# A change to a kernel

A Trainium2 kernel in Tile. Each change is traced through the code before it is run; then its result is given, and at the end why.

## The inputs

From the reference program:

~~~python
kernel_name = 'mk_gnn_resnorm_d1_gnn_r8_7450f4'
_drawn_inputs = setup_inputs
def setup_inputs(seed: int=0):
    np.random.seed(seed)
    _w = jnp.asarray
    def _rec_inputs():
        import jax
        import jax.numpy as jnp
        _gk = jax.random.key(seed)
        x = -0.0002117 + 1 * jax.random.normal(jax.random.fold_in(_gk, 1), (12500, 256), jnp.float32)
        src = jax.random.randint(jax.random.fold_in(_gk, 2), (200000,), 0, 12500, jnp.int32)
        dst = jnp.minimum((12500 * jax.random.uniform(jax.random.fold_in(_gk, 3), (200000,)) ** 2.0).astype(jnp.int32), 99999)
        _o = jnp.argsort(dst, stable=True)
        src = src[_o]
        dst = dst[_o]
        return (x, src, dst)
    x, src, dst = _rec_inputs()
    def _L0_gnn_setup():
        import jax, jax.numpy as jnp
        import numpy as np
        N_NODES = 12500
        N_EDGES = 200000
        D_FEAT = 256
        HIDDEN = 256
        OUT = 256
        def _glorot(key, shape):
            fan_in, fan_out = shape
            lim = np.sqrt(6.0 / (fan_in + fan_out))
            return jax.random.uniform(key, shape, jnp.float32, -lim, lim)
        def _sage_conv(x, src, dst, W_l, b_l, W_r):
            msgs = x[src]
            agg = jax.ops.segment_sum(msgs, dst, num_segments=N_NODES)
            deg = jax.ops.segment_sum(jnp.ones((src.shape[0],), x.dtype), dst, num_segments=N_NODES)
            mean = agg / jnp.maximum(deg, 1.0)[:, None]
            return mean @ W_l + b_l + x @ W_r
        key = jax.random.key(seed)
        ks = jax.random.split(key, 8)
        x = jax.random.normal(ks[0], (N_NODES, D_FEAT), jnp.float32)
        edge_index = jax.random.randint(ks[1], (2, N_EDGES), 0, N_NODES, jnp.int64)
        return {'x': x, 'edge_index': edge_index, 'W1_l': _glorot(ks[2], (D_FEAT, HIDDEN)), 'b1': jnp.zeros((HIDDEN,), jnp.float32), 'W1_r': _glorot(ks[3], (D_FEAT, HIDDEN)), 'W2_l': _glorot(ks[4], (HIDDEN, HIDDEN)), 'b2': jnp.zeros((HIDDEN,), jnp.float32), 'W2_r': _glorot(ks[5], (HIDDEN, HIDDEN)), 'W3': _glorot(ks[6], (HIDDEN, OUT)), 'b3': jnp.zeros((OUT,), jnp.float32)}
    _L0_gnn_all = _L0_gnn_setup()
    _L0_gnn_in = {k: v for k, v in _L0_gnn_all.items() if k in ('W1_l', 'b1', 'W1_r', 'W2_l', 'b2', 'W2_r', 'W3', 'b3')}
    del _L0_gnn_all
    return {'x': x, 'src': src, 'dst': dst, 'L0_gnn_W1_l': _L0_gnn_in['W1_l'], 'L0_gnn_b1': _L0_gnn_in['b1'], 'L0_gnn_W1_r': _L0_gnn_in['W1_r'], 'L0_gnn_W2_l': _L0_gnn_in['W2_l'], 'L0_gnn_b2': _L0_gnn_in['b2'], 'L0_gnn_W2_r': _L0_gnn_in['W2_r'], 'L0_gnn_W3': _L0_gnn_in['W3'], 'L0_gnn_b3': _L0_gnn_in['b3']}
def setup_inputs(seed=0):
    import zlib
    import numpy as np
    out = dict(_drawn_inputs(seed))
    spreads = {'L0_gnn_b1': (0.0, 0.1), 'L0_gnn_b2': (0.0, 0.1), 'L0_gnn_b3': (0.0, 0.1)}
    factors = {}
    for name, (base, spread) in spreads.items():
        noise = np.random.default_rng([zlib.crc32(name.encode()), seed]).standard_normal(out[name].shape)
        drawn = base * np.exp(spread * noise) if base else spread * noise
        out[name] = jnp.asarray(drawn.astype(out[name].dtype))
    for name, factor in factors.items():
        out[name] = (out[name] * factor).astype(out[name].dtype)
    return out
~~~

## The kernel

This version passes the check below. Parts that the changes do not touch are left out, as marked.

~~~python
from contextlib import ExitStack
from itertools import chain, islice
import concourse.bass as bass
import concourse.tile as tile
from concourse import mybir
from concourse._compat import with_exitstack
F32 = mybir.dt.float32
F32R = mybir.dt.float32r
F16 = mybir.dt.float16
BF16 = mybir.dt.bfloat16
I32 = mybir.dt.int32
U16 = mybir.dt.uint16
U8 = mybir.dt.uint8
AF = mybir.ActivationFunctionType
OP = mybir.AluOpType
PSUM = bass.MemoryType.PSUM
DRAM = bass.MemoryType.DRAM
DVE = mybir.EngineType.DVE
# ... lines 19 to 21 left out
IN_ORDER = mybir.DependencyInfo(mybir.DependencyClass.NoSync, mybir.DependencyReason.DATA)
LANDED = mybir.DependencyInfo(mybir.DependencyClass.Sync, mybir.DependencyReason.DATA)
P = 128
LN_EPS = 1e-5
def kernel_body(tc, x, src, dst, w1l, b1, w1r, w2l, b2, w2r, w3, b3, out):
    args = (x, src, dst, w1l, b1, w1r, w2l, b2, w2r, w3, b3, out)
    with tc.tile_pool(name="flag", bufs=1) as pool:
# ... lines 29 to 52 left out
):
# ... lines 54 to 56 left out
    NB = -(-N // P)
    NC = D // P
    FIELDS, DIGIT = 4, 4
    NP = -(-NB // FIELDS)
    G, W = 4, 32
    NT = -(-E // P)
# ... lines 63 to 68 left out
    assert D % P == 0 and E % 2 == 0 and G * W == P and NB % 2 == 0
    def slack(t):
        return [by for since, by in SLACKS if since <= t][-1]
# ... lines 72 to 76 left out
    COUNTED = [(0, 512), (512, 1024), (1024, 1536), (1536, 2048), (2048, 2560)]
    HOT1, HOT2, N1 = 2560, 2560, 5
    NCG = len(COUNTED)
    def before_node(n, step):
        return max(t for t in range(0, NT, step) if t == 0 or at_most(t) < n)
    lows = [before_node(n0, G) for n0, _ in COUNTED]
    highs = [min(t for t in range(0, NT, G) if at_least(t) >= n1) for _, n1 in COUNTED]
    FROM1, FROM2 = before_node(HOT1, 2 * G), before_node(HOT2, 2 * G)
    NONE1, NONE2 = before_node(HOT1, G), before_node(HOT2, G)
    HT = highs[-1]
    HC = -(-HT // P)
    FIRST = P
    ROOMS = [5, 5, 7, 7] + [5] * 5 + [7] * 5 + [9] * 5 + [10] * 4
    WIDEST = max(ROOMS)
    assert HT <= 32 * len(ROOMS) and lows[1] >= FIRST
    def room(t):
        return ROOMS[t // 32]
    C0 = FROM1 // P
    MIXED2 = (FROM2, FROM2 + -(-(highs[-1] - FROM2) // (2 * G)) * 2 * G)
# ... lines 96 to 99 left out
    assert MIXED2[1] <= PAIRS
    LAST, SOON = 2, 4 * G
    LATE0 = (NB - LAST) * P
    assert FROM2 + SOON <= MIXED2[1] and groups[first2 + 1] == (FROM2 + 2 * G, 2)
# ... lines 104 to 108 left out
    h2_d = dram.tile([P, NB, 2, D], F32, name="h2_d")
    xw_d = dram.tile([P, NB, D], F32, name="xw_d")
    CW = DN + WIDEST
    count_d = dram.tile([P, NP, DN], U16, name="count_d")
    counted_only = ExitStack()
    ctx.enter_context(counted_only)
    count_tables = counted_only.enter_context(tc.tile_pool(name="count_tables", bufs=1, side="right"))
    src_t = consts.tile([P, (CH - C0) * P], I32, name="src_t")
    lo_t = consts.tile([P, (CH - C0) * P], BF16, name="lo_t")
    lo_t2 = consts.tile([P, MIXED2[1] - MIXED2[0]], BF16, name="lo_t2")
    lo2 = consts.tile([P, len(groups)], F32, name="lo2")
# ... lines 120 to 134 stand in the diff
    lanes_4 = count_tables.tile([P, P, G], BF16, name="lanes_4")
# ... lines 136 to 142 stand in the diff
    found = consts.tile([P, 2 * FIELDS], F32, name="found")
    hist = consts.tile([P, HC, WIDEST], BF16, name="hist")
    start = consts.tile([P, HC], F32, name="start")
    TESTS = 16
    bad = consts.tile([P, TESTS], F32, name="bad")
    nc.vector.memset(bad, 0.0)
    n_tests = 0
    def test(p=P, p0=0):
        nonlocal n_tests
        n_tests += 1
        assert n_tests <= TESTS
        return bad[p0:p0 + p, n_tests - 1:n_tests]
    early = ctx.enter_context(tc.tile_pool(name="early", bufs=1))
    chosen_pool = ctx.enter_context(tc.tile_pool(name="chosen", bufs=1))
# ... lines 157 to 165 left out
    offs, at = [], 0
    for g, n in enumerate(tiles_of):
        if g == N1:
            at = 0
        offs.append(spare[32:33, at:at + n].bitcast(I32) if g < N1 else lists[32:33, at:at + n])
        at += n
    assert sum(tiles_of[:N1]) <= RN + P
# ... lines 173 to 179 left out
    class Values:
        def __init__(self, row, i0, engine, top):
            self.row, self.i0, self.engine, self.top, self.have = row, i0, engine, top, {}
        def at(self, i):
            if i not in self.have:
                a = i - self.i0
                n = min(REGS, self.row.shape[1] - a)
                _, v = nc.values_load_multi_w_load_instructions(
                    self.row[0:1, a:a + n], engines=[self.engine], min_val=0, max_val=self.top,
                    skip_runtime_bounds_check_because="it is clamped where it is made")
                self.have = {i + k: v[k] for k in range(n)}
            return self.have[i]
    def select(g, r, second):
        t0, n = groups[g]
        lo, since = (lo_t2, MIXED2[0]) if second and t0 < MIXED2[1] else (lo_t, C0 * P)
        if second and t0 < FROM2 + SOON:
            lo, since = soon_lo, FROM2
        a = t0 - since + r
        one = chosen_pool.tile([P, G, W], F32, name="one", bufs=AHEAD + 2)
        nc.vector.tensor_tensor(
            one, lo[:, a:a + n * (G - 1) + 1:n].unsqueeze(2).to_broadcast([P, G, W]),
            lane_b[:, :W].unsqueeze(1).to_broadcast([P, G, W]), op=OP.is_equal)
# ... lines 202 to 209 left out
    AHEAD = 2
    class Gathers:
# ... lines 212 to 221 left out
        def step(self):
            before = self.last
# ... lines 224 to 226 left out
        def gathered(self, i):
            (gr, r), g = self.rounds[i], got[i % NGOT]
            t0, n = groups[gr]
            landing, at = [], {}
# ... lines 231 to 244 left out
            one, two = self.chosen.pop(i)
            if r == 0 and self.second:
                if self.halves is None:
# ... lines 248 to 252 left out
            if self.second and t0 < FROM2 + SOON and r == n - 1:
                for i in range(LAST):
                    for k in range(n):
                        for j in reversed(range(G)):
                            t = t0 + j * n + k
                            if t in self.some:
                                nc.tensor.matmul(part_ps[j * W:(j + 1) * W, :width], lhsT=missed[t][:, i],
                                                 rhs=last_h[i], start=False, stop=False)
            for j in reversed(range(G)):
                row = at.get(j, max(at))
                strip = nc.tensor.matmul(part_ps[j * W:(j + 1) * W, :width], lhsT=one[:, j],
                                         rhs=g[:, row, DW - width:], start=r == 0, stop=r == n - 1)
                for name in landing:
                    tc.add_manual_dep(strip.ins, name, LANDED, reason="rows of the other strips")
                landing = []
            strips.append(strip.ins.name)
# ... lines 269 to 271 left out
            nc.scalar.copy(some[:, :width], part_ps[:, :width])
            return gr, some, two
        def summed(self, gr, some, two, done):
# ... lines 275 to 279 left out
            n0 = self.at.at(gr)
            own = sums[:, :, bass.ds(n0, P)]
            if self.width > D:
                heads = [t.bitcast(BF16).rearrange("p (n h) -> p n h", h=2)[:, :, 1] for t in (some[:, :P], two)]
                nc.tensor.matmul(sum_ps[:, NC], lhsT=heads[0], rhs=heads[1], start=True, stop=True)
                deg = degs[:, bass.ds(n0, P)]
                adds.append(nc.vector.tensor_add(deg, deg, sum_ps[0:1, NC]).ins)
            assert min(at_most(groups[gr][0]), N) + P <= P * (
                RB + min(b for b in range(self.hot // P, NB + 1) if b not in done))
            adds.append(nc.vector.tensor_add(own, own, sum_ps[:, :NC]).ins)
    zero = consts.tile([P, 1], F32, name="zero")
    zeros = zero.unsqueeze(2).to_broadcast([P, NC, P])
    eps = consts.tile([P, 1], F32, name="eps")
    keep = ctx.enter_context(tc.tile_pool(name="keep", bufs=1))
    split = keep.tile([P, 2, 2, D], F32, name="split")
    assert NP * CW % 2 == 0 and len(COUNTED) == 5
    counts_flat = [keep.tile([P, 2 * NP * CW], U16, name=f"counts{i}") for i in range(2)]
    counts = [t[:, i * NP * CW:(i + 1) * NP * CW].rearrange("p (b d) -> p b d", b=NP)
              for t in counts_flat for i in range(2)]
    HELD = [counts[3], counts[2], counts[1], counts[0], counts[0]]
    EARLY_SPLITS = (5, 5, 5, 5)
# ... lines 301 to 307 stand in the diff
    dense_pool = ctx.enter_context(tc.tile_pool(name="dense_ps", bufs=1, space=PSUM))
    block_pool = None
    MOST, MOST_LATE = 4, 4
    HALF = {3: {1: 0, 2: 1}, 6: {1: 0, 2: 0, 3: 1, 4: 1, 5: 0}}
    GAP = {3: {1: 2, 2: 1}, 6: {1: 2, 2: 1, 3: 4, 4: 3, 5: 1}}
    SUMS = {3: 2, 6: 3}
    HELD_UP = {3: (2,), 6: (2, 3, 5)}
    BESIDE = 0.92
    ROUND, GROUP, DEGREE = (0.73, 0.24, 0.0), (0.46, 0.64, 0.37), (0.15, 0.23, 0.0)
    upto = {}
    given, out_of = set(), []
    load = [0.0, 0.0, 0.0]
    def layer(gathers, block, n_pieces, dense, room_for, left, late=iter(())):
# ... lines 321 to 334 left out
        def begin():
# ... lines 336 to 340 left out
            if waiting:
                b, *of = waiting.pop(0)
            elif tail and early < min(begun + 2, NB):
                b, of, early = early, [], early + 1
            else:
                return
            p = block(b, *of)
            next(p)
            queue.append([b, p, n_pieces - 1, turn + 1])
# ... lines 350 to 370 left out
        def summed(before):
# ... lines 372 to 376 left out
            while begun < left_after(before[0]):
                upto[begun] = len(adds)
                if begun >= early:
                    waiting.append((begun,))
# ... lines 381 to 400 left out
        for i in range(i0, n - left):
            before = gathers.step()
# ... lines 403 to 413 left out
        for i in range(n - left, n + 1):
            settled_before = set(upto)
            if i < n - 3:
                before = gathers.step()
# ... lines 418 to 441 left out
    def opened(words):
# ... lines 443 to 448 left out
        shift, word = words
# ... lines 450 to 455 left out
    def freed(load, n):
        if len(used) >= n and used[-n] < len(strips):
            tc.add_manual_dep(load.ins, strips[used[-n]], LANDED, reason="products done")
    PAIRS_IN, WIDE = 3, 4
    def loaded(b, back, table):
# ... lines 461 to 463 left out
        if table is h2_d:
            tc.add_manual_dep(load.ins, rows_after, LANDED, reason="the first layer's last gathers")
        return rows
    AHEAD_OF = set()
    def splitting():
# ... lines 469 to 503 left out
        ps, last = None, None
        for i in range(len(order)):
# ... lines 506 to 508 left out
            for v in range(2):
                x_t = transposed(raw[i][:, v, 1], turned(), "own_t")
                yield COST_TURN
                if last:
                    yield multiplied(*last)
                last = i, v, x_t
        yield multiplied(*last)
    def held(g):
        t = None
        def of(b):
# ... lines 519 to 523 left out
        return of
    def widened(b, counted, seen):
        wide = wide_pool.tile([P, DN], F32, name="wide", bufs=WIDE)
        if seen is None:
            nc.scalar.copy(wide.bitcast(F32R), counted)
# ... lines 529 to 532 left out
    def products(n0, counts_of, table, into, seen=None):
        ps = [pool.tile([P, DN], F32, name=name)
              for pool, name in ((dense_pool, "dense_ps"), (beside_pool, "beside_ps"))]
        rows, wide = {}, {}
        for b in range(0, NB, 2):
# ... lines 538 to 543 left out
            for u in (b, b + 1):
# ... lines 545 to 549 left out
                used.append(len(strips))
                yield COST_PRODUCT
        assert all(b in given for b in out_of)
        out_of[:] = range(n0 // P, (n0 + DN) // P)
        for i, t in enumerate(into):
            for c in range(NC):
                nc.scalar.copy(t[:, c], ps[c][:, i * 256:(i + 1) * 256])
            for j in range(256 // P):
                yield n0 // P + i * (256 // P) + j, t[:, :, j * P:(j + 1) * P]
    def count(g, to):
        lo_g = lows[g]
        off_near = Values(offs[g], lo_g, DVE, NEAR - room(FIRST - 1))
        off_act = Values(offs[g], lo_g, ACT, COUNTED[g][1] - COUNTED[g][0])
        n_pick = 0
        ahead, made, copies = {}, {}, []
        if lo_g < FIRST:
# ... lines 566 to 619 stand in the diff
                    yield 0.0, 0.0, 0.6
    def degrees(blocks):
        ps = beside_pool.tile([P, DN], F32, name="beside_ps")
        for b in range(blocks):
            n0 = b * P
            chunks = [c for c in range(HC) if at_most((c + 1) * P) + WIDEST > n0 and at_least(c * P) <= n0 + P]
            for c in chunks:
                begins = work.tile([P, P + WIDEST], BF16, name="begins")
                nc.vector.tensor_scalar(begins, steps[:, :P + WIDEST], start[:, c:c + 1], float(WIDEST - n0),
                                        op0=OP.subtract, op1=OP.is_equal)
                for k in range(WIDEST):
                    nc.tensor.matmul(ps[:, b:b + 1], lhsT=begins[:, WIDEST - k:WIDEST - k + P],
                                     rhs=hist[:, c, k:k + 1], start=c == chunks[0] and k == 0,
                                     stop=c == chunks[-1] and k == WIDEST - 1)
                yield COST_DEGREES
        deg = work.tile([P, blocks], F32, name="d_deg", bufs=1)
        nc.vector.tensor_scalar(deg, ps[:, :blocks], 1.0, None, op0=OP.max)
        nc.vector.reciprocal(rdeg[:, :blocks], deg)
# ... lines 638 to 649 stand in the diff
            p = min(left, key=lambda p: p[2] / p[1])
            cost = next(p[0], None)
            if cost is None:
                left.remove(p)
            else:
                p[2] += max(cost)
                yield cost
    def moved(out, in_):
        for b0 in range(0, NP, PART):
            nc.sync.dma_start(out[:, b0:b0 + PART], in_[:, b0:b0 + PART])
            yield COST_REST
    def dense(waiting, made):
        ready = []
        for p in made:
            if isinstance(p[0], float):
                yield p
            else:
                ready.append(p)
        waiting.extend(ready)
    def counting(*gs):
# ... lines 670 to 672 left out
        return one_by_one(), sum(max(count_cost(t)) for g in gs for t in range(lows[g], highs[g]))
    def moving(out, in_):
        return moved(out, in_), NP // PART * max(COST_REST)
    def passed(waiting, g, table, into, seen=None):
        return dense(waiting, products(COUNTED[g][0], held(g), table, into, seen)), NB * max(COST_PRODUCT)
    def late_rows():
        nonlocal soon_src
        assert SOON <= HOT1 // P
        soon_src = work.tile([P, SOON], I32, name="soon_src", tag="d_deg", bufs=1)
        soon_key = work.tile([P, SOON], F32, name="soon_key", tag="begins")
        soon_far = work.tile([P, SOON], F32, name="soon_far", tag="begins")
        e = FROM2 - C0 * P
        nc.vector.tensor_copy(soon_key, src_t[:, e:e + SOON])
        nc.vector.tensor_scalar(soon_src, soon_key, float(LATE0 - 1), None, op0=OP.min)
        nc.vector.tensor_scalar(soon_key, soon_key, -float(LATE0), None, op0=OP.add)
        nc.vector.tensor_scalar(soon_far, soon_key, 0.0, 1000.0, op0=OP.is_ge, op1=OP.mult)
        nc.vector.tensor_tensor(soon_lo, soon_far, lo_t2[:, :SOON], op=OP.add)
        yield COST_REST
        ps = [count_pool.tile([P, 512], F32, name="count_ps") for _ in range(LAST)]
        live = range(NONE2, FROM2 + SOON)
        for t in live[::2]:
            c = t - FROM2
            from_last = work.tile([P, 2, LAST * P], BF16, name="from_last", tag="low")
# ... lines 696 to 702 stand in the diff
                for i in range(LAST):
                    at = (t + k - live.start) * W
                    nc.tensor.matmul(ps[i][:, at:at + W], lhsT=from_last[:, k, i * P:(i + 1) * P], rhs=to[:, k],
                                     start=True, stop=True)
            yield 0.3, 0.9, 0.0
        for i in range(LAST):
            part = work.tile([P, len(live), W], BF16, name="missed", tag="x_sb")
            nc.scalar.copy(part, ps[i][:, :len(live) * W].rearrange("p (t w) -> p t w", w=W))
            missed[i] = part
        yield 0.0, 0.0, 0.9
    def stages_1(waiting):
# ... lines 714 to 718 left out
        rows_pool = layer_1.enter_context(tc.tile_pool(name="rows_1", bufs=1))
        wide_pool = rows_pool
        into = [rows_pool.tile([P, NC, 256], F32, name=f"sums_{i}", bufs=1) for i in range(2)]
        counted = chain(*(count(g, HELD[g]) for g in (2, 1, 0)))
        cost = sum(counting(g)[1] for g in (2, 1, 0)) / 3
        steps_of = sum(highs[g] - lows[g] for g in (2, 1, 0)) // 3
        assert highs[2] - lows[2] < steps_of and highs[1] - lows[1] < steps_of
        yield [passed(waiting, 3, x2_d, into), (chain(late_rows(), islice(counted, steps_of)), cost + 7.0),
               moving(count_d, HELD[3][:, :, :DN])]
        yield [passed(waiting, 2, x2_d, into), (islice(counted, steps_of), cost)]
        yield [passed(waiting, 1, x2_d, into), (counted, cost)]
        yield [passed(waiting, 0, x2_d, into), counting(4)]
        yield [passed(waiting, 4, x2_d, into)]
    def stages_2(waiting):
        into = sums_a, sums_b
        HELD[3] = HELD[0]
        for g in (0, 4, 2, 1, 3):
            yield [passed(waiting, g, h2_d, into, seen[:, :, g])] + (
                [moving(HELD[3][:, :, :DN], count_d)] if g == 4 else [])
    def all_found():
        sums_of = work.tile([P, FIELDS], F32, name="sums_of", bufs=1)
        nc.vector.tensor_reduce(found[:, FIELDS:], seen.rearrange("p k g b -> p k (g b)"),
                                axis=mybir.AxisListType.X, op=OP.add)
        ps = block_bank()
# ... lines 743 to 745 left out
        n_bad = work.tile([1, 1], F32, name="n_bad", bufs=1)
        nc.vector.tensor_reduce(n_bad, sums_of[0:1], axis=mybir.AxisListType.X, op=OP.add)
        nc.vector.tensor_scalar(flag, n_bad, n_unfit, 1.0, op0=OP.add, op1=OP.min)
# ... lines 749 to 754 left out
    def load_rows(table, n_rows, b, name, tag=None, pool=None):
        t = (pool or work).tile([P, D], F32, name=name, tag=tag or name)
# ... lines 757 to 761 left out
    def transposed(t, ps, name, tag=None, relu=False):
# ... lines 763 to 778 left out
    def settled(op, since):
        for add in adds[since:]:
            tc.declare_no_dep(op.ins, add, reason="these sums are of later blocks")
        tc.add_manual_dep(op.ins, adds[since - 1].name, LANDED, reason="the block's sums")
    def sage(b, agg, since, wl, own):
        ps = block_bank()
# ... lines 785 to 803 left out
    def first_block(b, agg=None):
        assert b in AHEAD_OF
# ... lines 806 to 808 left out
        deg_row, since = None, None
        yield 0.0, 0.0, 0.0
        def summed(ps):
# ... lines 812 to 814 left out
            since = upto[b]
# ... lines 816 to 843 left out
    def last_block(b, agg=None):
        h_sb = load_rows(h_d, NB * P, b, "h_sb", pool=h_pool)
        of_ring = agg is None
        since = None
# ... lines 848 to 850 left out
        ps = block_bank()
# ... lines 852 to 856 left out
        if of_ring:
            overlap(b, False)
            agg, _ = ring(b)
            since = upto[b]
# ... lines 861 to 886 left out
        def tile(self, shape, dtype, name):
            n = 1
            for s in shape[1:]:
                n *= s
            size = n * (2 if dtype in (BF16, F16, U16) else 4)
            a, self.at = self.at, -(-(self.at + size) // 32) * 32
            assert self.at <= 2 * NP * CW * 2, (name, self.at)
            t = self.flat[:shape[0], a // 2:(a + size) // 2]
            t = t if dtype == U16 else t.bitcast(dtype)
            if len(shape) == 3:
                t = t.rearrange("p (a b) -> p a b", a=shape[1])
            return t
    soon_done, later_on = Area(counts_flat[0]), Area(counts_flat[1])
# ... lines 900 to 932 left out
    with nc.allow_non_contiguous_dma(reason="one edge of each tile"):
# ... lines 934 to 964 left out
    part = soon_done.tile([P, 1], I32, name="part")
    nc.gpsimd.iota(part, pattern=[[1, 1]], base=0, channel_multiplier=1)
# ... lines 967 to 976 left out
    def columns(t, cs, to, name, t0=0, a=None, b=None, bank=None, narrow=True):
        a, b = cs[0] * P if a is None else a, cs[1] * P if b is None else b
        for c0 in range(cs[0], cs[1], 4):
            n = min(4, cs[1] - c0)
            if bank is None:
                ps = su_ps.tile([P, 4, P], F32, name=name + "_ps", tag="col")
            else:
                ps = bank()
            for c in range(n):
                nc.tensor.transpose(ps[:, c], t[:, c0 - t0 + c], ident)
            i, j = max(a, c0 * P), min(b, (c0 + n) * P)
            own, flat = to[:, i - a:j - a], ps.rearrange("p c l -> p (c l)")[:, i - c0 * P:j - c0 * P]
            if narrow:
                nc.vector.tensor_scalar(own, flat, -2000.0, 32000.0, op0=OP.max, op1=OP.min)
            else:
                nc.scalar.copy(own, flat)
# ... lines 993 to 1012 left out
    def others(cs, hot, to, name, a=None, b=None, bank=None):
        c0, c1 = cs
# ... lines 1015 to 1031 left out
    nc.vector.tensor_scalar(q_ge, q_f, 0.0, None, op0=OP.is_ge)
    nc.vector.scalar_tensor_tensor(sel, q_f, float(W), q_ge, op0=OP.is_lt, op1=OP.mult)
    sel0 = soon_done.tile([1, P], F32, name="sel0")
    nc.vector.memset(sel0, -1.0)
    after = mixed_pool.tile([P, 4, P], F32, name="after", tag="mixed").rearrange("p a l -> p (a l)")[:, :len(groups)]
    nc.tensor.matmul(after, lhsT=sel, rhs=firsts, start=True, stop=False)
    nc.tensor.matmul(after, lhsT=sel0, rhs=firsts[0:1], start=False, stop=True)
    within = soon_done.tile([P, 1], I32, name="within")
    nc.vector.tensor_scalar(within, part, W - 1, None, op0=OP.bitwise_and)
    within_f = soon_done.tile([P, 1], F32, name="within_f")
    nc.vector.tensor_copy(within_f, within)
    first_tables = nc.vector.tensor_scalar(lo2, after, within_f, None, op0=OP.add)
    nc.vector.memset(ones, 1.0)
    nc.scalar.copy(sums.rearrange("p c n -> p (c n)"), zero.to_broadcast([P, NC * (RN + P)]))
    nc.scalar.copy(spare, zero.to_broadcast([P, RN + P]))
    in_order.close()
    def later(op):
        tc.add_manual_dep(op.ins, first_tables.ins.name, LANDED, reason="the first gathers' tables")
# ... lines 1050 to 1053 left out
    def some_split(n):
        nonlocal n_split
        for _ in range(n):
            n_split += next(splitter, None) is not None
    def early_round():
        before = gathers_1.step()
        if before:
            gathers_1.summed(*before, set())
    early_round()
    some_split(EARLY_SPLITS[0])
    later(nc.vector.tensor_copy(steps, steps_f))
    later(nc.vector.tensor_copy(lanes_4, lane.unsqueeze(2).to_broadcast([P, P, G])))
    bits = soon_done.tile([P, HC, P], I32, name="bits")
    low = soon_done.tile([P, HC, P], F32, name="low")
    later(nc.vector.tensor_scalar(bits, src_i[:, :HC], P - 1, None, op0=OP.bitwise_and))
    nc.vector.tensor_copy(low, bits)
    columns(low, (0, HC), low_t, "low", 0, 0, HT, narrow=False)
    early_round()
    some_split(EARLY_SPLITS[1])
    high = soon_done.tile([P, HC, P], F32, name="high")
    bits = soon_done.tile([P, HC, P], I32, name="bits2")
    nc.vector.tensor_scalar(bits, src_i[:, :HC], 8, 1, op0=OP.arith_shift_right, op1=OP.bitwise_and)
    nc.vector.tensor_scalar(high, bits, 15.0, 1.0, op0=OP.mult, op1=OP.add)
    nc.vector.tensor_scalar(bits, src_i[:, :HC], 7, 1, op0=OP.arith_shift_right, op1=OP.bitwise_and)
    nc.vector.tensor_scalar(low, bits, 255.0, 1.0, op0=OP.mult, op1=OP.add)
# ... lines 1079 to 1085 stand in the diff
    nc.vector.tensor_copy(high, bits)
    later(nc.vector.tensor_copy(start[:, 0:1], fours_i))
    nc.vector.tensor_copy(start[:, 1:], first[:, 1:HC])
    f1 = later_on.tile([1, HC * P], F32, name="f1")
    later(nc.vector.tensor_copy(f1, f1_i))
    off_f = later_on.tile([1, HC * P], F32, name="off_f")
    ends_of = later_on.tile([P, 2, HC], F32, name="ends_of")
    nc.vector.tensor_copy(ends_of[:, 0], start)
    later(nc.vector.tensor_copy(ends_of[:, 1], nxt_i[:, :HC, P - 1]))
    all_keys = later_on.tile([P, HC, P], F32, name="all_keys")
    nc.vector.scalar_tensor_tensor(all_keys, dst_f[:, :HC], float(NP), high, op0=OP.mult, op1=OP.add)
# ... lines 1097 to 1102 stand in the diff
        ats.reverse()
        at = ats[0]
# ... lines 1105 to 1115 stand in the diff
        nc.vector.tensor_scalar(offs[g], of, -float(COUNTED[g][0]), None, op0=OP.add)
        if lows[g] < FIRST:
            nc.vector.tensor_scalar(offs[g][:, :FIRST - lows[g]], of[:, :FIRST - lows[g]],
                                    float(int(at_most(FIRST))), None, op0=OP.min)
    tables_of(3)
    early_round()
    some_split(EARLY_SPLITS[3])
    setup_ps.close()
    def count_bank():
        return count_pool.tile([P, 512], F32, name="count_ps").rearrange("p (a l) -> p a l", l=P)
    def testing():
        for g in (2, 1, 0, *range(4, NCG)):
            tables_of(g, count_bank)
            yield 0.7, 3.0, 1.2
        others((MIXED2[0] // P, -(-MIXED2[1] // P)), HOT2, lo_t2, "lo2", *MIXED2, bank=count_bank)
        yield 0.5, 1.5, 0.0
        for k in range(FIELDS):
            within = scr[:, :HC]
            nc.vector.tensor_scalar(within, dst_f[:, :HC], float(HOT2), None, op0=OP.is_lt)
            nc.vector.scalar_tensor_tensor(within, unit_r, float((1, 256, 16, 4096)[k]), within, op0=OP.is_equal,
                                           op1=OP.mult, accum_out=found[:, k:k + 1])
        yield 0.0, 5.0, 0.0
        nxt_f = nxt_i.bitcast(F32)
        later(nc.vector.tensor_copy(nxt_f, nxt_i))
        nc.vector.scalar_tensor_tensor(scr, dst_f, 0.0, nxt_f, op0=OP.add, op1=OP.is_gt,
                                       accum_out=test())
        yield 0.0, 2.9, 0.0
        nc.vector.tensor_scalar(nxt_f, dst_f, float(N), None, op0=OP.is_lt)
        nc.vector.scalar_tensor_tensor(scr[:, C0:], rel[:, C0:], float(W), nxt_f[:, C0:], op0=OP.is_ge,
                                       op1=OP.mult, accum_out=test())
        yield 0.0, 2.4, 0.0
        scr2 = later_on.tile([P, len(groups)], F32, name="scr2")
        nc.vector.tensor_scalar(scr2, lo2, float(P), 0.0, op0=OP.is_ge, op1=OP.add,
                                accum_out=test())
        law, scr4 = (later_on.tile([1, NG], F32, name=name) for name in ("law", "scr4"))
        for sign in (-1, 1):
            for since, by in SLACKS:
                c = -(-since // G)
                later(nc.vector.tensor_scalar(law[:, c:], fours[:, c:], float(G) / NT,
                                              float(sign * by) / NT, op0=OP.mult, op1=OP.add))
            nc.vector.tensor_scalar(law, law, 0.0, None, op0=OP.max)
            nc.vector.tensor_tensor(law, law, law, op=OP.mult)
            nc.vector.tensor_scalar(scr4, f4[0:1], -float(sign), None, op0=OP.add)
            nc.vector.scalar_tensor_tensor(scr4, law, float(N), scr4, op0=OP.mult,
                                           op1=OP.is_gt if sign < 0 else OP.is_lt,
                                           accum_out=test(1))
            yield 0.0, 2.5, 0.0
        roomy = later_on.tile([P, HC], F32, name="roomy")
        nc.vector.memset(roomy, float(FAR))
        for t in range(0, HT, 32):
            n = min(32, HT - t)
            nc.vector.memset(roomy[t % P:t % P + n, t // P:t // P + 1], float(room(t)))
        yield 0.0, 2.2, 0.0
        nc.vector.tensor_tensor(rel[:, :HC], dst_f[:, :HC],
                                start.unsqueeze(2).to_broadcast([P, HC, P]), op=OP.subtract)
        nc.vector.scalar_tensor_tensor(scr[:, :HC], rel[:, :HC], 0.0,
                                       roomy.unsqueeze(2).to_broadcast([P, HC, P]),
                                       op0=OP.add, op1=OP.is_ge, accum_out=test())
# ... lines 1174 to 1197 left out
    with ExitStack() as layer_1:
        count_pool = layer_1.enter_context(tc.tile_pool(name="count_ps", bufs=3, space=PSUM))
# ... lines 1200 to 1205 left out
    rows_pool = ctx.enter_context(tc.tile_pool(name="rows_2", bufs=1))
# ... lines 1207 to 1229 left out
    for late in loads:
        tc.add_manual_dep(late.ins, gathers_2.landing[0], LANDED, reason="the first gathers")
# ... lines 1232 to 1248 left out
):
# ... lines 1250 to 1252 left out
    NB = -(-N // P)
    NC = D // P
    EP = max(p for p in range(1, P + 1) if E % p == 0)
    EC = E // EP
    NT = (E + NB * (P - 1)) // P
    NCHUNK = next(c for c in (4, 2, 1) if EC % c == 0)
    CW = EC // NCHUNK
# ... lines 1260 to 1290 left out
    with nc.allow_non_contiguous_dma(reason="a bias, one element per partition"):
# ... lines 1292 to 1294 left out
    def after(later, earlier, reason):
        tc.add_manual_dep(later.ins, earlier.ins.name, mybir.DependencyInfo(
            mybir.DependencyClass.Sync, mybir.DependencyReason.DATA), reason=reason)
    with tc.tile_pool(name="sort", bufs=1) as sort, \
            tc.tile_pool(name="scan", bufs=3) as scan, \
            tc.tile_pool(name="sort_ps", bufs=1, space=PSUM) as sort_ps:
# ... lines 1301 to 1319 left out
        before = sort.tile([P, P], F32, name="before")
        nc.vector.tensor_scalar(before, diff, 0.0, None, op0=OP.is_gt)
# ... lines 1322 to 1333 left out
        counts = sort_ps.tile([EP, NB], F32, name="counts")
        nc.tensor.matmul(counts, lhsT=ones[:EP, :EP], rhs=hist, start=True, stop=True)
# ... lines 1336 to 1344 left out
        last = sort.tile([EP, NB], F32, name="last")
# ... lines 1346 to 1368 left out
        for c in range(NCHUNK):
            c0 = c * CW
# ... lines 1371 to 1407 left out
    keep = ctx.enter_context(tc.tile_pool(name="keep", bufs=1))
# ... lines 1409 to 1417 left out
    work = ctx.enter_context(tc.tile_pool(name="work", bufs=2))
    hot = ctx.enter_context(tc.tile_pool(name="hot", bufs=4))
# ... lines 1420 to 1423 left out
    def aggregate(table, width):
        at = []
        for t in range(NT):
            if t % REGS == 0:
                n = min(REGS, NT - t)
                _, at = nc.values_load_multi_w_load_instructions(
# ... lines 1430 to 1435 left out
            one = hot.tile([P, P], F32, name="one")
            nc.vector.tensor_scalar(one, lane, lo_f[:, t:t + 1], None, op0=OP.is_equal)
            ps = agg_ps.tile([P, D + 1], F32, name="ps")
# ... lines 1439 to 1453 left out
        ps = tr_ps.tile([P, NC, 2, P], F32, name=name + "_ps", tag="tr")
# ... lines 1455 to 1493 left out
        ps = mm_ps.tile([P, NC, 2 * P], F32, name="h2_ps")
# ... lines 1495 to 1530 left out
def kernel(**inputs):
# ... lines 1532 to 1538 left out
    for name in _INS:
        a = _np.ascontiguousarray(inputs[name])
        arrays[f"in_{name}_dram"] = a
        args.append(nc.dram_tensor(f"in_{name}_dram", a.shape, _mybir.dt.from_np(a.dtype), kind="ExternalInput").ap())
    shape = inputs["x"].shape
    args.append(nc.dram_tensor("out_0_dram", shape, _mybir.dt.float32, kind="ExternalOutput").ap())
# ... lines 1545 to 1548 left out
~~~

## The check

Each version is built for the chip and then run in the instruction-level simulator with its race detector on. The run must end, and the outputs must be finite and agree with the reference within bounds. A version can fail by a data race, a semaphore race, a deadlock, NaN or inf, wrong values, a read of memory that it has not written, or a refusal by the build. The simulator fills memory that was never written with NaN and refuses most reads of bytes that still belong to an earlier tile. Tile gives a tile its slot at its first write; tiles of one tag take their slots in the order in which the code first writes them, while other ready work may be reordered; a deadlock over slots is found when the kernel is built.

## Change 1, to the kernel above

~~~diff
--- before.py
+++ after.py
@@ -120,15 +120,12 @@
     low_t = count_tables.tile([P, HT], BF16, name="low_t")
     spans = [(lows[g] // P, -(-highs[g] // P)) for g in range(NCG)]
     tiles_of = [highs[g] - lows[g] for g in range(NCG)]
-    after_from = [max(t, FIRST - G) for t in lows]
     def by_group(widths, dtype, name):
         t = count_tables.tile([P, sum(widths)], dtype, name=name)
         return t, [t[:, sum(widths[:i]):sum(widths[:i + 1])] for i in range(len(widths))]
     tables, key_t = by_group(tiles_of, F32, "tables")
     unit_t = count_tables.tile([P, HT], F32, name="unit_t")
-    unit_b = count_tables.tile([P, HT], BF16, name="unit_b")
-    _, after_t = by_group([highs[g] - after_from[g] for g in range(NCG)], BF16, "afters")
-    assert all(t % G == 0 for t in (*lows, *highs, *after_from))
+    assert all(t % G == 0 for t in (*lows, *highs))
     ident = consts.tile([P, P], F32, name="ident")
     LW = 130
     lanes_5 = consts.tile([P, 5, LW // 5 + 2], F16, name="lanes_5")
@@ -136,7 +133,7 @@
     PART = 5
     assert NP % PART == 0
     lane_b = consts.tile([P, P], BF16, name="lane_b")
-    SW = max(WIDEST * NP, P + WIDEST, LAST * P)
+    SW = max((WIDEST + 1) * NP, P + WIDEST, LAST * P)
     steps = count_tables.tile([P, SW], F16, name="steps")
     assert WIDEST * NP <= DN
     ones = consts.tile([P, 1], F32, name="ones")
@@ -301,7 +298,7 @@
     NEAR = int(at_most(FIRST)) + room(FIRST - 1)
     assert CW % 2 == 0 and 3 * NEAR <= CW
     near = counts_flat[1].bitcast(F32)[:, NP * CW // 2:].rearrange("p (b d) -> p b d", b=NP)[:, :, CW // 2 - NEAR:]
-    picks = [keep.tile([P, WIDEST * NP], BF16, name=f"pick{i}") for i in range(3)]
+    picks = [keep.tile([P, (WIDEST + 1) * NP], BF16, name=f"pick{i}") for i in range(4)]
     work = ctx.enter_context(tc.tile_pool(name="work", bufs=2))
     split_only = ExitStack()
     raw_pool = split_only.enter_context(tc.tile_pool(name="raw", bufs=1, side="right"))
@@ -566,54 +563,59 @@
             for b in range(0, NP, PART):
                 nc.scalar.copy(near[:, b:b + PART, :NEAR], zero.unsqueeze(2).to_broadcast([P, PART, NEAR]))
                 yield COST_REST
-        def zero_one(keys, n, name):
-            t = work.tile([P, n, G], BF16, name=name)
-            nc.vector.tensor_tensor(t, lanes_4[:, :n], keys.unsqueeze(1).to_broadcast([P, n, G]),
-                                    op=OP.is_equal)
-            return t
+        def columns_of(t):
+            return (room(t) + (t >= FIRST - 1)) * NP
         def pick(t):
             nonlocal n_pick
-            w, j, a = room(t), t % G, t - after_from[g]
+            n, j = columns_of(t), t % G
             i = n_pick % len(picks)
             r = picks[i]
             n_pick += 1
-            nc.vector.tensor_scalar(r[:, :w * NP], steps[:, :w * NP], key_t[g][:, t - lo_g:t - lo_g + 1],
+            nc.vector.tensor_scalar(r[:, :n], steps[:, :n], key_t[g][:, t - lo_g:t - lo_g + 1],
                                     unit_t[:, t:t + 1], op0=OP.is_equal, op1=OP.mult)
             if j == 0:
-                made["low"] = zero_one(low_t[:, t:t + G], P, "low")
-                if a >= 0:
-                    aft = zero_one(after_t[g][:, a:a + G], NP, "aft")
-                    nc.vector.tensor_tensor(aft, aft, unit_b[:, t:t + G].unsqueeze(1).to_broadcast([P, NP, G]),
-                                            op=OP.mult)
-                    made["aft"] = aft
-            return r, made["low"][:, :, j], made["aft"][:, :, j] if a >= 0 else None
-        before = None
+                low = made["low"] = work.tile([P, P, G], BF16, name="low")
+                nc.vector.tensor_tensor(low, lanes_4, low_t[:, t:t + G].unsqueeze(1).to_broadcast([P, P, G]),
+                                        op=OP.is_equal)
+            return r, made["low"][:, :, j]
+        before, held_in, taken = None, [], 0
         for t in range(lo_g, highs[g]):
             for u in (t, t + 1):
                 if u < highs[g] and u not in ahead:
                     ahead[u] = pick(u)
-            r, s, aft = ahead.pop(t)
-            w = room(t)
-            j, n_in = (t % G, G) if t < FIRST else (0, 1)
-            if j == 0:
-                ps = count_pool.tile([P, 512], F32, name="count_ps")
-            alone = t < FIRST or before is None
-            if not alone:
-                nc.tensor.matmul(ps[:, :NP], lhsT=before[0], rhs=before[1], start=True, stop=False,
-                                 skip_group_check=True)
-            nc.tensor.matmul(ps[:, :w * NP], lhsT=s, rhs=r[:, :w * NP], start=j == 0 and alone,
-                             stop=j == n_in - 1, skip_group_check=not alone)
-            of = ps[:, :w * NP].rearrange("p (d s) -> p s d", s=NP)
+            r, s = ahead.pop(t)
+            n = room(t) * NP
             if t < FIRST:
-                if j == n_in - 1:
-                    into = near[:, :, bass.ds(off_near.at(t - j), w)]
-                    nc.vector.tensor_tensor(into, into, of, op=OP.add)
+                j = t % G
+                if j == 0:
+                    ps = count_pool.tile([P, 512], F32, name="count_ps")
+                nc.tensor.matmul(ps[:, :n], lhsT=s, rhs=r[:, :n], start=j == 0, stop=j == G - 1)
+                if j == G - 1:
+                    into = near[:, :, bass.ds(off_near.at(t - j), room(t))]
+                    nc.vector.tensor_tensor(into, into, ps[:, :n].rearrange("p (d s) -> p s d", s=NP), op=OP.add)
             else:
-                copies.append(nc.scalar.copy(to[:, :, bass.ds(off_act.at(t), w)], of).ins)
-                if len(copies) > 1:
-                    tc.add_manual_dep(copies[-1], copies[-2].name, IN_ORDER, reason="later nodes' counts come last")
+                if not held_in:
+                    ps, taken = count_pool.tile([P, 512], F32, name="count_ps"), 0
+                    if before is not None:
+                        nc.tensor.matmul(ps[:, :NP], lhsT=before[0], rhs=before[1], start=True, stop=False,
+                                         skip_group_check=True)
+                held_in.append((t, taken))
+                last = t + 1 == highs[g] or len(held_in) == TOGETHER or taken + n + room(t + 1) * NP > 512
+                nc.tensor.matmul(ps[:, taken:taken + n + (0 if last else NP)], lhsT=s,
+                                 rhs=r[:, :n + (0 if last else NP)], start=taken == 0 and before is None,
+                                 stop=last, skip_group_check=True)
+                taken += n
+                if last:
+                    for u, a in held_in:
+                        of = ps[:, a:a + room(u) * NP].rearrange("p (d s) -> p s d", s=NP)
+                        copies.append(nc.scalar.copy(to[:, :, bass.ds(off_act.at(u), room(u))], of).ins)
+                        if len(copies) > 1:
+                            tc.add_manual_dep(copies[-1], copies[-2].name, IN_ORDER,
+                                              reason="later nodes' counts come last")
+                    held_in = []
             yield count_cost(t)
-            before = s, aft
+            if t >= FIRST - 1:
+                before = s, r[:, n:n + NP]
             if t == FIRST - 1:
                 for b in range(0, NP, PART):
                     nc.scalar.copy(to[:, b:b + PART, :NEAR], near[:, b:b + PART, :NEAR])
@@ -638,12 +640,13 @@
     COST_DEGREES, COST_REST, COST_SPLIT = (0.5, 0.25, 0.0), (0.0, 0.0, 0.3), (0.95, 1.25, 0.7)
     COST_TURN, COST_AHEAD = (0.5, 0.0, 0.37), (0.95, 0.0, 0.0)
     COST_PRODUCT = (1.0, 0.2, 0.62)
+    TOGETHER = 2
     def count_cost(t):
         n = room(t) * NP
         on_dve = 0.34 + 0.00026 * n
         if t < FIRST:
             return n / 2350, on_dve + (0.5 if t % G == G - 1 else 0.0), 0.0
-        return n / 2350 + 0.06, on_dve + 0.1, 0.24 + 0.00094 * n
+        return (n + NP / 2) / 2350 + 0.03, on_dve, 0.24 + 0.00094 * n
     def mixed(*parts):
         left = [[what, whole, 0.0] for what, whole in parts]
         while left:
@@ -696,7 +699,7 @@
             for k in range(2):
                 nc.vector.tensor_scalar(from_last[:, k], steps[:, :LAST * P], soon_key[:, c + k:c + k + 1], None,
                                         op0=OP.is_equal)
-            to = work.tile([P, 2, W], BF16, name="to", tag="aft")
+            to = work.tile([P, 2, W], BF16, name="to")
             nc.vector.tensor_tensor(to, lo_t2[:, c:c + 2].unsqueeze(2).to_broadcast([P, 2, W]),
                                     lane_b[:, :W].unsqueeze(1).to_broadcast([P, 2, W]), op=OP.is_equal)
             for k in range(2):
@@ -1079,7 +1082,6 @@
     unit_r = later_on.tile([P, HC, P], F32, name="unit_r")
     nc.vector.tensor_tensor(unit_r, low, high, op=OP.mult)
     columns(unit_r, (0, HC), unit_t, "unit", 0, 0, HT, narrow=False)
-    nc.vector.tensor_copy(unit_b, unit_t)
     early_round()
     some_split(EARLY_SPLITS[2])
     nc.vector.tensor_scalar(bits, src_i[:, :HC], 9, None, op0=OP.arith_shift_right)
@@ -1097,6 +1099,16 @@
     most_c = max(b - a for a, b in spans)
     ats = [later_on.tile([P, 2, HC], F32, name=f"at{i}") for i in range(2)]
     keys = [later_on.tile([P, most_c, P], F32, name=f"key{i}") for i in range(2)]
+    rooms = later_on.tile([P, HC], F32, name="rooms")
+    nc.vector.memset(rooms, 0.0)
+    for t in range(FIRST, HT, 32):
+        n = min(32, HT - t)
+        nc.vector.memset(rooms[t % P:t % P + n, t // P:t // P + 1], float(room(t) * NP))
+    is_last = later_on.tile([P, 1], F32, name="is_last")
+    nc.vector.tensor_copy(is_last, part)
+    nc.vector.tensor_scalar(rooms[:, 0:1], is_last, float(FIRST - 1), float(room(FIRST - 1) * NP),
+                            op0=OP.is_ge, op1=OP.mult)
+    shifted = later_on.tile([P, 1, HC], F32, name="shifted").rearrange("p one c -> p (one c)")
     def tables_of(g, bank=None):
         c0, c1 = spans[g]
         n = c1 - c0
@@ -1105,11 +1117,20 @@
         nc.vector.tensor_scalar(at[:, :, :n], ends_of[:, :, c0:c1], float(COUNTED[g][0]),
                                 float(COUNTED[g][1]), op0=OP.max, op1=OP.min)
         nc.vector.tensor_scalar(at[:, :, :n], at[:, :, :n], float(NP), None, op0=OP.mult)
-        for i, (to, name, since) in enumerate(((key_t[g], "key", lows[g]), (after_t[g], "aft", after_from[g]))):
-            key = keys[i]
-            nc.vector.tensor_tensor(key[:, :n], all_keys[:, c0:c1],
+        key, aft = keys
+        for i in range(2):
+            nc.vector.tensor_tensor(keys[i][:, :n], all_keys[:, c0:c1],
                                     at[:, i, :n].unsqueeze(2).to_broadcast([P, n, P]), op=OP.subtract)
-            columns(key, (c0, c1), to, name, c0, since, highs[g], bank=bank, narrow=False)
+        shift = shifted[:, :n]
+        nc.vector.tensor_tensor(shift, at[:, 0, :n], at[:, 1, :n], op=OP.subtract)
+        nc.vector.tensor_tensor(shift, shift, rooms[:, c0:c1], op=OP.add)
+        if c0 == 0:
+            nc.vector.scalar_tensor_tensor(shift[:, 0:1], rooms[:, 0:1], 0.0, shift[:, 0:1], op0=OP.is_gt,
+                                           op1=OP.mult)
+        nc.vector.scalar_tensor_tensor(aft[:, :n], aft[:, :n], 0.0, shift.unsqueeze(2).to_broadcast([P, n, P]),
+                                       op0=OP.is_ge, op1=OP.mult)
+        nc.vector.tensor_tensor(key[:, :n], key[:, :n], aft[:, :n], op=OP.add)
+        columns(key, (c0, c1), key_t[g], "key", c0, lows[g], highs[g], bank=bank, narrow=False)
         of = off_f[:, lows[g]:highs[g]]
         nc.vector.tensor_scalar(of, f1[:, lows[g]:highs[g]], float(COUNTED[g][0]), float(COUNTED[g][1]),
                                 op0=OP.max, op1=OP.min)
~~~

### Trace

1. Hunks in order.
- Tables: `after_from`, `unit_b` and `after_t` go; the assert shrinks.
- `SW` becomes `max((WIDEST + 1) * NP, ...)`, so `steps` widens.
- `picks`: four tiles of `(WIDEST + 1) * NP` columns instead of three of `WIDEST * NP`.
- `count`: carries come from extra columns of `r`; up to two tiles share one `count_ps` bank; copies are delayed.
- `TOGETHER = 2`; a new cost.
- `late_rows`: `to` has its own tag.
- `unit_b`'s fill goes.
- Setup: `rooms`, `is_last`, `shifted` in `later_on`; `tables_of` merges the two keys.

2. Numbers: N = 12500, NB = 98, NP = 25, WIDEST = 10, HC at most 6. `SW` = max(275, 138, 256) = 275, formerly 256. Values to 274 are exact in fp16. `steps` is filled by `tensor_copy(steps, steps_f)`; the declaration of `steps_f` is left out, and nothing printed gives it a width other than `SW`. `begins` and `from_last` read only the first 138 and 256 columns.

3. Does the merged key equal the old carry key? `key = all_keys - at0`, `aft = all_keys - at1`, both times NP. Where `aft >= 0`, `key` gains `at0 - at1 + rooms`, giving `aft + room * NP`. An edge whose node is the next tile's first node therefore lands in columns `room*NP .. room*NP+24`. Others gain 0. Keys stay below 2^24, so fp32 is exact.

4. Is the own window now short of that node? Yes, its own column gets nothing from moved edges. The next tile's window begins at that node, receives the carry in columns 0..24, and its copy comes later and overwrites. The old window also had that column overwritten, so the final count is the same. Could a node cover a whole middle tile and lose a carry? At t = 128 the node is near 84, with about 97 edges on average, less than a tile; denser nodes are in t < FIRST. The old code likewise carried one tile only.

5. Early tiles. For chunk 0, `rooms[:, 0:1]` is `(part >= 127) * 175`, so only tile 127 has a nonzero room; the `is_gt` line zeroes `shift` for tiles 0..126. Tile 127's `at0` is its four-tile start, which cancels in the sum. `columns_of(127)` = 8 * 25 = 200, so its carry columns 175..199 are made; tile 126 makes 175. The `near` add takes 175 columns only. Its copy into `to` is traced before tile 128's copy overwrites the carried node.

6. Last tiles of a group. When next start is at least n1, `at1` is n1*NP, and moved edges go to offset 512 or beyond. `CW` is 522 and rooms are at most 10, so 512 + 10 stays inside. The tile at `highs - 1` writes no carry because `last` is true. `room(t + 1)` is evaluated only after `t + 1 == highs[g]` is false, so no index beyond `ROOMS`.

7. One PSUM bank, two tiles. At t = 128 (room 5): the carry matmul has `start=True` on columns 0..24; the Trainium skill's PSUM page says this clears the bits of the whole bank on the written quadrants. Tile 128 writes 0..149 with `start=False`: 0..24 add, 25..149 overwrite. Tile 129 writes 125..249: 125..149 add the carry, the rest overwrite. Widest case: room 10, first writes 0..274, second 250..499, below 512. A group's first tile with `before` None has `start=True` itself and writes all of its columns. Every column read was written: 0..2n-1. An odd remainder has `last` true and writes just n. `stop` on the last, `skip_group_check=True` on all of these.

8. Might another group's `start=True` clear this bank while it is open across a `yield`? Each `count_ps` tile is its own full bank ([P, 512] fp32), and there are three. One is held here; `late_rows` takes two but runs before the chained counting begins. A held bank needs the next tile's pick and matmul and then the copies that read it; no cyclic wait on slots is visible.

9. Are picks reused too soon? During trip t, pick t+1 is written, while `before` refers to t-1 and the current to t: three live of four. In the second tile of a pair `before` is unused, and refreshed afterwards. `low` has two buffers: at t = 4k+3 generation k+1 takes the slot of k-1, last read as `before[0]` no later than t = 4k, already written in the code. The picks are tracked tiles, so write-after-read waits come with them. Their contents are written up to `columns_of`, which covers `n + NP` from t = 127 on.

10. Delayed copies: `off_act.at(u)` is called for t-1 then t, ascending, so the batch in `have` is replaced only forwards. `IN_ORDER` still chains every copy, both windows of a bank included. ScalarE reads PSUM and writes uint16 SBUF as earlier.

11. New tables. `rooms` is zeroed, then filled in 32-partition pieces from t = 128 (columns 1..), then column 0 is overwritten. `is_last` reads `part`, an iota in `soon_done`, written before; counting into those bytes is traced later. `shifted` is viewed to [P, HC], HC at least n. In-place `aft` reads and writes the same elements, fp32 in SBUF, legal on VectorE. `keys` is read by `columns` after both operations; tracking orders the next `tables_of`. No NaN source: every operand is written.

12. Space. `later_on` grows by three 32-byte pieces against 52200; the total cannot be formed. `picks` grows from 1500 to 2200 bytes, while `unit_b` and the afters leave the tables and `aft` leaves `work`. In layer 2, where the tables are closed, the growth is several hundred bytes; that sum also cannot be formed.

13. Removed names: `unit_b`, `after_t`, `after_from`, `zero_one` have no remaining printed use. `TOGETHER` is assigned before any `count` generator runs. Tag `to` fits its [P, 2, W] tile.

14. Forecast. The riskiest new access is the carry into the shared bank's columns n..n+24; the pre-matmul's or first matmul's start and the in-order PE writes close it. Unseen space totals and the `steps_f` width leave some doubt; no fault was found in the printed lines, so a pass is expected.

Verdict before the run: it passes the check (chance of passing: 84 in 100).

### Result

The version passed the check.

## Why change 1 passed

A near version read memory that it had not written, or went out of bounds:

~~~text
RuntimeError: Attempt to read data for sbuf tensor counts1_118 (id: 37) accessed memory that's partially uninitialized
~~~

From that version to this one:

~~~diff
--- before.py
+++ after.py
@@ -1101,7 +1101,8 @@
     keys = [later_on.tile([P, most_c, P], F32, name=f"key{i}") for i in range(2)]
     rooms = later_on.tile([P, HC], F32, name="rooms")
-    for t in range(0, HT, 32):
+    nc.vector.memset(rooms, 0.0)
+    for t in range(FIRST, HT, 32):
         n = min(32, HT - t)
-        nc.vector.memset(rooms[t % P:t % P + n, t // P:t // P + 1], float(room(t) * NP) if t >= FIRST else 0.0)
+        nc.vector.memset(rooms[t % P:t % P + n, t // P:t // P + 1], float(room(t) * NP))
     is_last = later_on.tile([P, 1], F32, name="is_last")
     nc.vector.tensor_copy(is_last, part)
~~~

The place most easily broken is `rooms`, a [P, HC] table filled in pieces of 32 tiles. `HC` is `HT` divided by 128, rounded up, so the last column can belong only partly to counted tiles. By the assert, `HT` is at most 32 * 23 = 736, and the dst law puts node 2560 near tile 707 of 1563. With `HC` = 6, column 5 would then be written on at most 96 partitions. The exact `HT` is in lines left out.

`tables_of` reads whole columns on all 128 partitions: `nc.vector.tensor_tensor(shift, shift, rooms[:, c0:c1], op=OP.add)`. The line that keeps this right is `nc.vector.memset(rooms, 0.0)`, before the pieces.

The near version lacked it; its loop from 0 to `HT` stored zeros below `FIRST` but wrote nothing past `HT`. `rooms` is cut from `later_on`, which is `Area(counts_flat[1])`, the tile named `counts1`; the message names `counts1_118` as partially uninitialized. It does not name the reading instruction; the add is likely, by group 4 at the latest, whose span ends at column `HC`. The rule, for a read like this add, is the message's: every byte that it covers must have been written.

On a chip. No chip run of this version is shown, and a pass in the simulator leaves that open.

The trace in hindsight. The forecast was right. Step 11 decided it with "`rooms` is zeroed" and "every operand is written". It did not say why the zeroing matters: the pieces stop at `HT`, and the read covers the whole last column. Step 14 instead named the carry into columns n..n+24 as the riskiest access.

Left-out lines carried the width of `steps_f` (step 2), the space totals (step 12) and the order of counting after setup in those bytes (step 11). The result settles, for the simulator, the space doubt, the `steps_f` doubt and the slot doubt of step 8.

To carry over. When a new per-tile table is filled piece by piece up to a count that need not fill its last column, and is then read in whole columns, check that something writes the remaining partitions before the first read.
